# Decoder layer: causal attention, gated cross-attention mixing, top-2 expert feed-forward

A Trainium2 kernel in Tile, and a series of changes to it. Each change is traced through the code, then its result is given.

The kernel keeps x in two SBUF tiles `xs` and runs attention batch by batch over four quads of heads, with a second mixing stage and the router interleaved as a list of steps. For each unit of four batches, `count` turns the router's choices into slots, and `send` scatters each token's row, with its weights and token number, to its slot in the DRAM tile `table`, where every expert owns a region of 4096 rows. `plan` gives out 51 blocks of one expert each, 128 or 256 rows, in four rounds; each block loads its rows and its expert's weights by register offset, runs up, Gelu and down on PE and ScalarE, and scatter-adds the weighted result into `acc`. Partly filled last blocks are completed with zero rows from `send_pads`, and a closing DMA copies `acc` to `out`. Tile derives the semaphores from the accesses, less the pairs named in `tc.declare_no_dep`; in the block loop PE, ACT and SP keep the order of the code.

## The inputs

The reference program's inputs, by name, type and shape:

~~~text
x: float32 [16, 256, 256]
ctx_1024: float32 [16, 256, 256]
L0_attn_W_qkv: float32 [16, 256, 48]
L0_attn_W_out: float32 [16, 16, 256]
L0_xattn_ifgate_w: float32 [16, 768]
L0_xattn_ifgate_b: float32 [16]
L0_xattn_outnorm_w: float32 [256]
L0_ffn_router_w: float32 [256, 8]
L0_ffn_router_b: float32 [8]
L0_ffn_expert_up: float32 [8, 1024, 256]
L0_ffn_expert_down: float32 [8, 256, 1024]
~~~

## The kernel

This version passes the check below. Parts that the changes do not touch are left out, as marked.

~~~python
import math
from contextlib import ExitStack
import numpy as np
import concourse.bass as bass
import concourse.tile as tile
from concourse import mybir
from concourse.bass_utils import run_bass_kernel_spmd
from concourse.masks import make_identity
from concourse._compat import with_exitstack
F32 = mybir.dt.float32
I32 = mybir.dt.int32
SP, PE, ACT = mybir.EngineType.SP, mybir.EngineType.PE, mybir.EngineType.Activation
AF = mybir.ActivationFunctionType
ALU = mybir.AluOpType
AX = mybir.AxisListType
PSUM = bass.MemoryType.PSUM
P = 128
B, S, D = 16, 256, 256
NA, HA = 16, 16
NQ = NA // 4
NX, HX = 8, 32
E, FF = 8, 1024
SC = S // P
DC = D // P
FC = FF // P
GB = 8
UB = 4
TB = 256
HP = 32
PB = 3
UT = UB * SC
EARLY = 2
SUB = TB // P
REGION = B * S
TOKENS = B * S
ROW = D + E + 1
def halves(u):
    return (2 * u * UB * S - E * (P - 1)) // P + 1
HALF = [halves(1)]
PAIR = [(halves(2) - HALF[0] - E) // 2]
PAIR.append((halves(3) - HALF[0] - 2 * PAIR[0] - E) // 2)
PAIR.append((halves(4) - HALF[0] - 2 * sum(PAIR) - E) // 2)
HALF.append((2 * TOKENS + E * (P - 1)) // P - HALF[0] - 2 * sum(PAIR))
FIRST = HALF[0]
SECOND = FIRST + PAIR[0]
THIRD = SECOND + PAIR[1]
NBLK = THIRD + PAIR[2] + HALF[1]
GAP = 12
UPS = 3
AHEAD = 4
CAP = 15.0
LN_EPS = 1e-5
NORM_EPS = 1e-6
BACKEND_EPS = 5e-5
# ... lines 55 to 70 left out
):
    nc = tc.nc
    const = ctx.enter_context(tc.tile_pool(name="const", bufs=1))
    xpool = ctx.enter_context(tc.tile_pool(name="x", bufs=1))
    dram = ctx.enter_context(tc.tile_pool(name="dram", bufs=1, space=bass.MemoryType.DRAM))
    nc.scalar.preload_act_table_set("natural_log_exp_and_others")
    xs = []
    for g in range(B // GB):
        xg = xpool.tile([P, GB, SC, ROW], F32, tag=f"x{g}", name=f"x{g}")
        xs.append(xg)
    def load(b):
        nc.sync.dma_start(out=xs[b // GB][:, b % GB, :, :D], in_=x[b].rearrange("(c p) d -> p c d", p=P))
    def xtile(b, c):
        return xs[b // GB][:, b % GB, c, :D]
    ident = const.tile([P, P], F32, name="ident")
    make_identity(nc, ident)
    ones = const.tile([P, P], F32, name="ones")
    nc.gpsimd.memset(ones, 1.0)
    earlier = const.tile([P, P], F32, name="earlier")
# ... lines 90 to 92 left out
    mask_a = const.tile([P, SC, P], F32, name="mask_a")
# ... lines 94 to 98 left out
    gain = const.tile([P, D], F32, name="gain")
    wrout_sb = const.tile([P, DC, E], F32, name="wrout_sb")
    brout_sb = const.tile([P, E], F32, name="brout_sb")
    def counted(shape, pattern, base, by_partition, name):
        i = const.tile(shape, I32, name=f"{name}_i")
        nc.gpsimd.iota(i, pattern=pattern, base=base, channel_multiplier=by_partition)
        f = const.tile(shape, F32, name=name)
        nc.gpsimd.tensor_copy(f, i)
        return f
    regions = counted([P, E], [[REGION, E]], 0, 0, "regions")
    numbers = counted([P, SUB, E], [[P, SUB], [0, E]], 0, 1, "numbers")
    thresholds = counted([P, TOKENS // P], [[P, TOKENS // P]], 0, 0, "thresholds")
    blocks = counted([P, NBLK], [[1, NBLK]], 0, 0, "blocks")
    falling = counted([P, E], [[-1, E]], E, 0, "falling")
    token = counted([P, B * SC], [[P, B * SC]], 0, 1, "token")
    for g in range(B // GB):
        nc.gpsimd.tensor_copy(
            xs[g][:, :, :, D + E].rearrange("p b c -> p (b c)"), token[:, g * GB * SC : (g + 1) * GB * SC]
        )
    table = dram.tile([E * REGION + TB, ROW], F32, tag="table", name="table")
    acc = dram.tile([TOKENS + TB, D], F32, tag="acc", name="acc")
    free = const.tile([P, E], F32, name="free")
    nc.vector.tensor_copy(free, regions)
    given = const.tile([P, E], F32, name="given")
    nc.vector.memset(given, 0.0)
    def statistics(b, mv, rstd):
        for c in range(SC):
            st = lstm.tile([P, 6], F32, tag="st", name="st", bufs=4)
            nc.vector.bn_stats(st, xtile(b, c))
            nc.vector.bn_aggr(mv[:, c, :], st)
        nc.vector.tensor_scalar(rstd, mv[:, :, 1], LN_EPS, None, ALU.add)
        nc.scalar.activation(rstd, rstd, AF.Ln)
        nc.scalar.activation(rstd, rstd, AF.Exp, scale=-0.5)
    def normalized(xn, b, mv, rstd, engine=nc.gpsimd):
        for c in range(SC):
            engine.tensor_scalar(
                xn[:, c, :], xtile(b, c), mv[:, c, 0:1], rstd[:, c : c + 1], ALU.subtract, ALU.mult
            )
    def transposed(pool, src):
        ps = pool.tile([P, DC, S], F32, tag="t", name="ps_t")
        for dc in range(DC):
            for c in range(SC):
                nc.tensor.transpose(ps[:, dc, c * P : (c + 1) * P], src(c, dc), ident)
        return ps
    mixers = ExitStack()
    lstm = mixers.enter_context(tc.tile_pool(name="lstm", bufs=2))
    ps_t = ctx.enter_context(tc.tile_pool(name="ps_t", bufs=2, space=PSUM))
    attention = ExitStack()
    ps_p = attention.enter_context(tc.tile_pool(name="ps_p", bufs=3, space=PSUM))
    singles = []
    def bank(shape, name):
        if singles:
            return singles[0].tile(shape, F32, tag="s", name=name)
        ps = ps_p.tile([P, 2, 512], F32, tag="s", name=name)[:, 0, : math.prod(shape[1:])]
        if len(shape) == 3:
            return ps.rearrange("p (a b) -> p a b", a=shape[1])
        if len(shape) == 4:
            return ps.rearrange("p (a b c) -> p a b c", a=shape[1], b=shape[2])
        return ps
    def four(name):
        if singles:
            tiles = [singles[0].tile([P, 3 * P], F32, tag="s", name=name) for _ in range(4)]
            return tiles, [(slice(h, h + 1), t[:, None, :]) for h, t in enumerate(tiles)]
        pairs_ = [ps_p.tile([P, 2, 512], F32, tag="s", name=name)[:, :, : 3 * P] for _ in range(2)]
        return [p[:, h, :] for p in pairs_ for h in range(2)], [
            (slice(2 * j, 2 * j + 2), p) for j, p in enumerate(pairs_)
        ]
    att = attention.enter_context(tc.tile_pool(name="att", bufs=2, side="right"))
    big = attention.enter_context(tc.tile_pool(name="big", bufs=1, side="right"))
    extra = const.tile([P, 1], F32, name="extra")
    nc.vector.tensor_reduce(extra, ident.rearrange("p (g h) -> p g h", h=HP)[:, :, HA], AX.X, ALU.add)
    ks = []
    for i in range(2):
        kt = big.tile([P, NQ, S], F32, tag=f"kt{i}", name=f"kt{i}")
        nc.vector.tensor_copy(kt.rearrange("p q s -> p (q s)"), extra.to_broadcast([P, NQ * S]))
        ks.append(kt)
    wqk_in = lstm.tile([P, DC, 2 * NA * HA], F32, tag="mb", name="wqk_in")
    wv_sb = big.tile([P, DC, NA * HA], F32, tag="wv_sb", name="wv_sb")
    wout_sb = lstm.tile([P, 2, D], F32, tag="xn", name="wout_sb", bufs=3)
# ... lines 178 to 187 left out
    wqk_sb = big.tile([P, DC, NA, 2, HA], F32, tag="wqk_sb", name="wqk_sb")
# ... lines 189 to 194 left out
    for i in range(2):
        v = big.tile([P, SC, NA, HP], F32, tag=f"v{i}", name=f"v{i}")
# ... lines 197 to 199 left out
    for i in range(2):
        m = big.tile([P, SC, HP], F32, tag=f"mxs{i}", name=f"mxs{i}")
        nc.gpsimd.memset(m, 0.0)
        mxs.append(m)
    wq = const.tile([P, SC, NA], F32, name="wq")
    def output_sums():
        ps = ps_t.tile([P, D], F32, tag="t", name="ps_wsum")
        for c in range(2):
            nc.tensor.matmul(ps, lhsT=ones, rhs=wout_sb[:, c, :], start=c == 0, stop=c == 1)
        own = const.tile([P, P // NA], F32, name="own")
        nc.vector.tensor_reduce(own, ident.rearrange("p (i l) -> p i l", l=NA), AX.X, ALU.add)
        for c in range(SC):
            wsel = big.tile([P, NA, P // NA], F32, tag="wsel", name="wsel")
# ... lines 213 to 216 left out
            nc.vector.tensor_reduce(wq[:, c, :], wsel, AX.X, ALU.add)
    def step(f, *args):
        return lambda: f(*args)
    seq, quads = {}, {}
    def start1(b):
        mv = lstm.tile([P, SC, 2], F32, tag="mv1", name="mv1")
        rstd = lstm.tile([P, SC], F32, tag="rstd1", name="rstd1")
        statistics(b, mv, rstd)
        xn = lstm.tile([P, SC, D], F32, tag="xn", name="xn", bufs=3)
        normalized(xn, b, mv, rstd, nc.gpsimd if b else nc.vector)
        seq[b] = {"xn": xn}
    def turn1(b):
        xn = seq[b]["xn"]
        ps = transposed(ps_t, lambda c, dc: xn[:, c, dc * P : (dc + 1) * P])
        xnt = att.tile([P, DC, S], F32, tag="xnt", name="xnt", bufs=1)
        nc.scalar.copy(xnt, ps)
        seq[b]["xnt"] = xnt
    def project(b, half):
        xnt = seq[b]["xnt"]
        if half == 0:
            seq[b]["qt"] = att.tile([P, NQ, S], F32, tag="qt", name="qt")
        ps = ps_t.tile([P, 2, S], F32, tag="t", name="ps_qk")
# ... lines 239 to 255 left out
    def project_v(b):
        xnt = seq[b]["xnt"]
        ps = ps_t.tile([P, SC, D], F32, tag="t", name="ps_v")
        for c in range(SC):
            for dc in range(DC):
                nc.tensor.matmul(
                    ps[:, c, :], lhsT=xnt[:, dc, c * P : (c + 1) * P], rhs=wv_sb[:, dc, :],
                    start=dc == 0, stop=dc == DC - 1,
                )
        nc.scalar.copy(vs[b % 2][:, :, :, :HA], ps.rearrange("p c (n h) -> p c n h", n=NA))
    def rows(h):
        return slice(HP * h, HP * h + HP)
    def diagonals(p):
        for block in (p[:, :, :P], p[:, :, S:]):
            nc.gpsimd.affine_select(
                out=block, in_=block, compare_op=ALU.is_ge, fill=0.0, base=0,
                pattern=[[0, 4], [1, P]], channel_multiplier=-1,
            )
    def maxima(k):
        b, quad = divmod(k, NQ)
        qt, kt, mx = seq[b]["qt"], ks[b % 2], mxs[k % 2]
        ps = [ps_p.tile([P, 2, 512], F32, tag="s", name="ps_s") for _ in range(2)]
        def channels(h):
            return slice(HP * h, HP * h + HA)
        for h in range(4):
            nc.tensor.matmul(
                ps[h // 2][:, h % 2, P : P + S], lhsT=qt[channels(h), quad, P:], rhs=kt[channels(h), quad, :],
                start=True, stop=True,
            )
        for h in range(4):
            nc.tensor.matmul(
                ps[h // 2][:, h % 2, :P], lhsT=qt[channels(h), quad, :P], rhs=kt[channels(h), quad, :P],
                start=True, stop=True,
            )
        less = att.tile([P, 4, SC, P], F32, tag="less", name="less", bufs=1)
        off = att.tile([P, 4], F32, tag="off", name="off")
        for j, p in enumerate(ps):
            part = slice(2 * j, 2 * j + 2)
            nc.vector.tensor_tensor(
                less[:, part], mask_a[:, None].to_broadcast([P, 2, SC, P]),
                p.rearrange("p h (c k) -> p h c k", c=SC)[:, :, :, :P], ALU.subtract,
            )
            nc.vector.tensor_reduce(off[:, part], p[:, :, P:S], AX.X, ALU.max)
        nc.vector.tensor_reduce(mx[:, :, :4].rearrange("p c h -> p h c"), less, AX.X, ALU.min)
        nc.vector.scalar_tensor_tensor(mx[:, 1, :4], off, -1.0, mx[:, 1, :4], ALU.mult, ALU.min)
        rowed = att.tile([P, SC, HP], F32, tag="rowed", name="rowed")
        nc.vector.transpose(rowed.rearrange("p c i -> p (c i)"), mx.rearrange("p c i -> p (c i)"))
        extras = qt.rearrange("(h r) n s -> r h n s", h=4)[HA, :, quad]
        for b_ in range(P // HP):
            nc.sync.dma_start(
                out=extras.rearrange("h (c s) -> h c s", c=SC)[:, :, HP * b_ : HP * b_ + HP],
                in_=rowed[HP * b_ : HP * b_ + 4],
            )
        quads[k] = {}
    def weights(k):
        b, quad = divmod(k, NQ)
        kt, qt = ks[b % 2], seq[b]["qt"]
        p = att.tile([P, 4, 3 * P], F32, tag="p", name="p", bufs=PB)
# ... lines 314 to 326 left out
    def values(k):
        b, quad = divmod(k, NQ)
        p, v = quads[k]["p"], vs[b % 2]
        if quad == 0:
            seq[b]["avt"] = att.tile([P, NQ, S], F32, tag="avt", name="avt", bufs=1)
        pa = ps_t.tile([P, S], F32, tag="t", name="ps_av")
# ... lines 333 to 344 left out
    def by_token(b):
        avt = seq[b]["avt"]
        for c in range(SC):
            ps = ps_t.tile([P, NA, HP], F32, tag="t", name="ps_o")
# ... lines 349 to 353 left out
            rs = att.tile([P, NA], F32, tag="rs", name="rs")
# ... lines 355 to 361 left out
    def reorder(g):
        outs = {}
        def gather(c, h0):
            if h0 == 0:
                outs[c] = lstm.tile([P, P, HA], F32, tag="mb", name="o")
            ps = bank([P, P, 4], "ps_r")
            for h in range(4):
                nc.tensor.transpose(
                    ps[:, :, h], avs[g][:, c, h0 + h, :, :].rearrange("p b n -> p (b n)"), ident
                )
            nc.scalar.copy(outs[c][:, :, h0 : h0 + 4], ps)
# ... lines 373 to 386 left out
    wg = lstm.tile([P, 2 * DC, 2, HP], F32, tag="wg", name="wg", bufs=1)
    nc.gpsimd.memset(wg, 0.0)
    wg_in = lstm.tile([P, 3 * DC, 2 * NX], F32, tag="wg_in", name="wg_in", bufs=1)
# ... lines 390 to 394 left out
    bg = lstm.tile([P, 2], F32, tag="bg", name="bg", bufs=1)
    nc.gpsimd.memset(bg, 0.0)
    for j in range(UB):
        nc.sync.dma_start(out=bg[HP * j : HP * j + NX, :], in_=bgate.rearrange("(i n) -> n i", i=2))
    nc.vector.tensor_scalar(bg, bg, 2.0 / CAP, None, ALU.mult)
    less_cap = lstm.tile([P, 1], F32, tag="less_cap", name="less_cap", bufs=1)
    nc.gpsimd.memset(less_cap, -CAP)
    sumcol = lstm.tile([P, HP], F32, tag="sumcol", name="sumcol", bufs=1)
    nc.gpsimd.memset(sumcol, 0.0)
    nc.gpsimd.memset(sumcol[:, :1], 1.0)
    mix, unit = {}, {}
    def load2(b):
        cin = lstm.tile([P, SC, D], F32, tag="cin", name="cin", bufs=UB + 2)
        nc.sync.dma_start(out=cin, in_=cx[b].rearrange("(c p) d -> p c d", p=P))
        mix.setdefault(b, {})["cin"] = cin
    def quick(b):
        return nc.vector if b >= GB else nc.gpsimd
    def start2(b):
        mv = lstm.tile([P, SC, 2], F32, tag="mv2", name="mv2")
        rstd = lstm.tile([P, SC], F32, tag="rstd2", name="rstd2")
        statistics(b, mv, rstd)
        xn = lstm.tile([P, SC, D], F32, tag="xn", name="xn2", bufs=3)
        normalized(xn, b, mv, rstd, quick(b))
        mix.setdefault(b, {})["xn"] = xn
    def turn2(b):
        m = mix[b]
        m["qt"] = lstm.tile([P, DC, S], F32, tag="qt2", name="qt2", bufs=UB + 1)
        m["ct"] = lstm.tile([P, DC, S], F32, tag="ct2", name="ct2", bufs=UB + 1)
        ps = transposed(ps_t, lambda c, dc: m["cin"][:, c, dc * P : (dc + 1) * P])
        nc.vector.tensor_copy(m["ct"], ps)
        ps = transposed(ps_t, lambda c, dc: m["xn"][:, c, dc * P : (dc + 1) * P])
        nc.scalar.copy(m["qt"], ps)
    def gates(u):
        pg = ps_t.tile([P, 2, S], F32, tag="t", name="ps_g")
# ... lines 429 to 436 left out
        r = lstm.tile([P, 2, S], F32, tag="r", name="r", bufs=1)
# ... lines 438 to 444 left out
        cs = lstm.tile([P, S], F32, tag="cs", name="cs", bufs=1)
        nc.vector.tensor_tensor_scan(cs, ones[:, :1].to_broadcast([P, S]), nl, 0.0, ALU.mult, ALU.add)
        a = lstm.tile([P, S], F32, tag="a", name="a", bufs=1)
        nc.vector.scalar_tensor_tensor(a, r[:, 0, :], -2.0 * CAP, cs, ALU.mult, ALU.add)
        mm = lstm.tile([P, S], F32, tag="mm", name="mm", bufs=1)
        nc.vector.tensor_tensor_scan(mm, a, a, -3.0e38, ALU.max, ALU.max)
        unit[u] = a, cs, mm
    def gates_out(u):
        a, cs, mm = unit[u]
        scratch = dram.tile([UB, NX, S], F32, tag=f"mm{u}", name=f"mm{u}")
        for j in range(UB):
            nc.sync.dma_start(out=scratch[j], in_=mm[HP * j : HP * j + NX, :])
        nc.vector.tensor_tensor(cs, cs, mm, ALU.subtract)
        unit[u] = a, cs, scratch
    def gates_by_token(u):
        a, cs, scratch = unit[u]
        ps = ps_t.tile([P, 2, SC, P], F32, tag="t", name="ps_g2")
# ... lines 462 to 464 left out
        at = lstm.tile([P, SC, UB, NX], F32, tag="at", name="at")
        em = lstm.tile([P, SC, UB, NX], F32, tag="em", name="em")
# ... lines 467 to 471 left out
    def maxima2(b):
        mb = lstm.tile([P, NX, S], F32, tag="mb", name="mb")
        nc.sync.dma_start(out=mb, in_=unit[b // UB][2][b % UB].partition_broadcast(P))
        mix[b]["mb"] = mb
        mix[b]["d"], mix[b]["ht"] = {}, {}
    def decay(b, dc):
        at, mb = unit[b // UB][0], mix[b]["mb"]
        d = lstm.tile([P, 4, 3 * P], F32, tag="d", name="d", bufs=PB)
# ... lines 480 to 485 left out
        mix[b]["d"][dc] = d
    def scores2(b, dc):
        m, d = mix[b], mix[b]["d"][dc]
        ps, parts_ = four("ps_sc")
# ... lines 490 to 502 left out
    def values2(b, dc):
        m = mix[b]
        cin, d = m["cin"], m["d"].pop(dc)
        m["ht"][dc] = lstm.tile([P, 2, S], F32, tag="ht", name="ht", bufs=3)
        ps = ps_t.tile([P, 2, S], F32, tag="t", name="ps_h")
# ... lines 508 to 518 left out
    def finish(b):
        m, ht = mix[b], mix[b]["ht"]
        em = unit[b // UB][1]
        pd = ps_t.tile([P, SC, DC, P], F32, tag="t", name="ps_d")
        ps = ps_t.tile([P, SC, DC, P], F32, tag="t", name="ps_hn")
# ... lines 524 to 529 left out
        den = lstm.tile(shape, F32, tag="den", name="den")
# ... lines 531 to 537 left out
        sq = lstm.tile([P, SC * NX, HX], F32, tag="sq", name="sq", bufs=1)
        nc.scalar.activation(sq, flat, AF.Square)
        g = lstm.tile([P, SC * NX], F32, tag="g", name="g")
# ... lines 541 to 554 left out
    def layer3(b):
        u, j = divmod(b, UB)
        if j == 0:
            routed[u] = {
                "mv": lstm.tile([P, UT, 2], F32, tag="mv3", name="mv3"),
                "rstd": lstm.tile([P, UT], F32, tag="rstd3", name="rstd3"),
                "logit": lstm.tile([P, UT, E], F32, tag="logit", name="logit", bufs=1),
# ... lines 562 to 567 left out
        for other in added:
            tc.declare_no_dep(i.ins, other, reason="blocks given out before have none of these tokens")
    def scale3(b):
        u, j = divmod(b, UB)
        r = routed[u]
        for c in range(SC):
            i = SC * j + c
            quick(b).tensor_scalar(
                xtile(b, c), xtile(b, c), r["mv"][:, i, 0:1], r["rstd"][:, i : i + 1], ALU.subtract, ALU.mult
            )
    def turn3(b):
        ps = transposed(ps_t, lambda c, dc: xtile(b, c)[:, dc * P : (dc + 1) * P])
        xt = lstm.tile([P, DC, S], F32, tag="sq", name="xt3", bufs=1)
        nc.scalar.copy(xt, ps)
        routed[b // UB]["xt"] = xt
    def logits(b):
        u, j = divmod(b, UB)
        xt = routed[u]["xt"]
        if j == 0:
            routed[u]["rowed"] = lstm.tile([P, 2, S], F32, tag="r", name="rowed", bufs=1)
        ps = ps_t.tile([P, S], F32, tag="t", name="ps_l")
# ... lines 589 to 595 left out
    def logits_by_token(u):
        rowed, logit = routed[u]["rowed"], routed[u]["logit"]
        ps = ps_t.tile([P, SC, P], F32, tag="t", name="ps_lt")
# ... lines 599 to 606 left out
    def by_tile(t):
        return t[:, :, None].to_broadcast([P, UT, E])
    def by_expert(t):
        return t[:, None, :].to_broadcast([P, UT, E])
    def small(tag, shape=(P, UT, E), bufs=1):
        return lstm.tile(list(shape), F32, tag=tag, name=tag, bufs=bufs)
    def softmax3(u):
        logit = routed[u]["logit"]
        red = small("red", (P, UT))
        nc.vector.tensor_reduce(red, logit, AX.X, ALU.max)
        nc.vector.tensor_tensor(logit, logit, by_tile(red), ALU.subtract)
        nc.scalar.activation(logit, logit, AF.Exp)
    def choose(u):
# ... lines 620 to 625 left out
        chosen = lstm.tile([P, 2, UT, E], F32, tag="chosen", name="chosen", bufs=1)
# ... lines 627 to 644 left out
        number = small("number", (P, E))
        nc.vector.tensor_reduce(number, sel.rearrange("p t e -> p e t"), AX.X, ALU.add)
        routed[u].update(chosen=chosen, sel=sel, number=number)
    def count(u):
        r = routed[u]
        ps = ps_t.tile([P, UT + 1, E], F32, tag="t", name="ps_n")
        for k in range(UT):
            nc.tensor.matmul(
                ps[:, k:UT, :].rearrange("p t e -> p (t e)"), lhsT=ones if k else earlier,
                rhs=r["sel"][:, : UT - k, :].rearrange("p t e -> p (t e)"), start=k == 0, stop=k == UT - 1,
                skip_group_check=True,
            )
        nc.tensor.matmul(ps[:, UT, :], lhsT=ones, rhs=r["number"], start=True, stop=True, skip_group_check=True)
        slot = small("slot")
        nc.vector.tensor_tensor(slot, ps[:, :UT, :], by_expert(free), ALU.add)
        nc.vector.tensor_tensor(free, free, ps[:, UT, :], ALU.add)
        mine = lstm.tile([P, 2, UT, E], F32, tag="mine", name="mine", bufs=1)
        nc.vector.tensor_tensor(mine, r["chosen"], slot[:, None].to_broadcast([P, 2, UT, E]), ALU.mult)
        placef = small("placef", (P, 2, UT))
        nc.vector.tensor_reduce(placef, mine, AX.X, ALU.add)
        place = lstm.tile([P, 2, UT], I32, tag="place", name="place")
        nc.vector.tensor_copy(place, placef)
        r["place"] = place
    def send(place, row):
        i = nc.gpsimd.indirect_dma_start(
            out=table, out_offset=bass.IndirectOffsetOnAxis(ap=place, axis=0), in_=row, in_offset=None,
            bounds_check=E * REGION - 1, oob_is_err=False,
        )
        for other in sent:
            tc.declare_no_dep(i.ins, other, reason="the slots of any two rows differ")
        for other in fetched:
            tc.declare_no_dep(i.ins, other, reason="blocks given out before have no slot that was still free")
        sent.append(i.ins)
    def send_unit(u, c0, c1):
        g, t0 = divmod(u * UT, GB * SC)
        source = xs[g].rearrange("p b c r -> p (b c) r")
        for i in range(c0, c1):
            for k in range(2):
                send(routed[u]["place"][:, k, i : i + 1], source[:, t0 + i, :])
    plans, blk = {}, {}
    def plan(pool, ids, size, last=False):
        n, name = len(ids), f"p{ids[0]}"
        k = size // P
        def tile_(tag, shape, own=False):
            return pool.tile(list(shape), F32, tag=f"{tag}{name if own else ''}", name=tag, bufs=1)
        def count_over(have, cnt, nt):
            over = tile_("over", (P, E, TOKENS // P))[:, :, :nt]
            nc.vector.tensor_tensor(
                over, cnt[:, :, None].to_broadcast([P, E, nt]),
                thresholds[:, None, :nt].to_broadcast([P, E, nt]), ALU.is_gt,
            )
            nc.vector.tensor_reduce(have, over, AX.X, ALU.add)
        cnt, have = tile_("cnt", (P, E)), tile_("have", (P, E))
        nc.vector.tensor_tensor(cnt, free, regions, ALU.subtract)
        if not last:
            nc.vector.tensor_scalar(cnt, cnt, 0.5 - P, None, ALU.add)
        count_over(have, cnt, TOKENS // P)
        nc.vector.tensor_tensor(have, have, given, ALU.subtract)
        if k > 1:
            nc.vector.tensor_scalar(cnt, have, 0.5 - k, float(P) / k, ALU.add, ALU.mult)
            count_over(have, cnt, TOKENS // size)
        end, begin = tile_("end", (P, E)), tile_("begin", (P, E))
        nc.vector.tensor_tensor_scan(end, ones[:, :1].to_broadcast([P, E]), have, 0.0, ALU.mult, ALU.add)
        nc.vector.tensor_tensor(begin, end, have, ALU.subtract)
        shape = [P, n, E]
        one, tmp = tile_("one", shape, True), tile_("tmp", shape, True)
        at = blocks[:, :n, None].to_broadcast(shape)
        nc.vector.tensor_tensor(one, at, begin[:, None, :].to_broadcast(shape), ALU.is_ge)
        nc.vector.tensor_tensor(tmp, at, end[:, None, :].to_broadcast(shape), ALU.is_lt)
        nc.vector.tensor_tensor(one, one, tmp, ALU.mult)
        origin = tile_("origin", (P, E))
        nc.vector.scalar_tensor_tensor(origin, begin, -float(k), given, ALU.mult, ALU.add)
        nc.vector.scalar_tensor_tensor(origin, origin, float(P), regions, ALU.mult, ALU.add)
        which = tile_("which", (P, 2, n), True)
        nc.vector.tensor_tensor(tmp, one, falling[:, None, :].to_broadcast(shape), ALU.mult)
        nc.vector.tensor_reduce(which[:, 0, :], tmp, AX.X, ALU.add)
        nc.vector.tensor_tensor(tmp, one, origin[:, None, :].to_broadcast(shape), ALU.mult)
        nc.vector.tensor_reduce(which[:, 1, :], tmp, AX.X, ALU.add)
        nc.vector.scalar_tensor_tensor(which[:, 1, :], blocks[:, :n], float(size), which[:, 1, :], ALU.mult, ALU.add)
        if last:
            used = tile_("used", (P, n))
            nc.vector.tensor_reduce(used, one, AX.X, ALU.add)
            nc.vector.tensor_scalar(which[:, 1, :], which[:, 1, :], -float(E * REGION), None, ALU.add)
            nc.vector.tensor_tensor(which[:, 1, :], which[:, 1, :], used, ALU.mult)
            nc.vector.tensor_scalar(which[:, 1, :], which[:, 1, :], float(E * REGION), None, ALU.add)
        nc.vector.tensor_scalar(which[:, 0, :], which[:, 0, :], -1.0, float(E), ALU.mult, ALU.add)
        nc.vector.tensor_scalar(which[:, 0, :], which[:, 0, :], float(E - 1), None, ALU.min)
        whichi = pool.tile([P, 2, n], I32, tag=f"whichi{name}", name="whichi", bufs=1)
        nc.vector.tensor_copy(whichi, which)
        if not last:
            nc.vector.tensor_scalar(end, end, float(n), None, ALU.min)
            nc.vector.tensor_scalar(begin, begin, float(n), None, ALU.min)
            nc.vector.tensor_tensor(end, end, begin, ALU.subtract)
            nc.vector.scalar_tensor_tensor(given, end, float(k), given, ALU.mult, ALU.add)
        for i, b in enumerate(ids):
            plans[b] = one[:, i : i + 1, :], whichi[:1, :, i : i + 1], len(sent)
            blk[b] = {"n": k}
    def mixing(group, slow):
# ... lines 743 to 745 left out
        def pause(n):
            return [None] * (n if slow else 0)
# ... lines 748 to 777 left out
                17: [(gates, u + 1)],
            }
        second[n0 - 1] = [(gates_out, u + 1), (gates_by_token, u + 1)]
        end = [(4, finish), (2, values2)] if slow else [(2, values2), (3, finish)]
        lags = ((1, scores2), *end, (5, layer3), (7, scale3), (8, turn3), (9, logits))
        rest, outgoing, part = [], [], 0
        for i in range(n + 16):
            if i < n and halves[i][0] is not None:
                b, dc = halves[i]
                rest.append(step(decay, b, dc))
                if dc == DC - 1 and b + 1 < b1 and b + 1 != ready:
                    rest.append(step(maxima2, b + 1))
            for lag, f in lags:
                if not 0 <= i - lag < n or halves[i - lag][0] is None:
                    continue
                b, dc = halves[i - lag]
                if f in (scores2, values2):
                    rest.append(step(f, b, dc))
                elif dc == DC - 1:
                    rest.append(step(f, b))
                    if f is logits and (b + 1) % UB == 0:
                        v = b // UB
                        rest += pause(1) + [step(logits_by_token, v), step(softmax3, v)] + pause(1)
                        rest += [step(choose, v)] + pause(2) + [step(count, v)] + pause(1)
                        outgoing = [step(send_unit, v, c, c + 1) for c in range(UT)]
            for _ in range(min(2, len(outgoing))):
                rest.append(outgoing.pop(0))
                if not outgoing:
                    rest += [step(f, *args) for f, *args in plans_of[v]]
                    part = part or len(rest)
            rest += [step(*x) for x in second.get(i, [])]
            if i == n0 - 1:
                rest.append(step(maxima2, ready))
        return first, rest[:part], rest[part:]
    avs = {}
    def attend_next(k):
        b, quad = divmod(k, NQ)
        if k < B * NQ:
            maxima(k)
        if b + 1 < B:
            if quad == 0:
                turn1(b + 1)
            elif quad < NQ - 1:
                project(b + 1, quad - 1)
        if 0 <= k - 2 < B * NQ:
            weights(k - 2)
        if 0 <= k - 4 < B * NQ:
            done, part = divmod(k - 4, NQ)
            if done % GB == 0 and part == 0:
                avs[done // GB] = big.tile([P, SC, HA, GB, NA], F32, tag="av", name="av")
            values(k - 4)
        if b + 1 < B and quad == NQ - 1:
            project_v(b + 1)
        if 0 <= k - 4 < B * NQ and part == NQ - 1:
            by_token(done)
        if quad == NQ - 2 and b + 2 < B:
            start1(b + 2)
# ... lines 835 to 841 left out
    nc.vector.tensor_scalar(gain, gain, 1.0, None, ALU.add)
    k0 = GB * NQ + 4
    last = B * NQ + 4
    def take(steps):
        f = steps.pop(0)
        if f is not None:
            f()
    def take_evenly(steps, done, total):
        while steps and (all_steps - len(steps)) * total < all_steps * done:
            take(steps)
    for k in range(k0):
        attend_next(k)
    tail = NBLK - THIRD
    pairs = [THIRD + (2 * i + 1) * tail // (2 * PAIR[2]) for i in range(PAIR[2])]
    rests = [i for i in range(THIRD, NBLK) if i not in pairs]
    late = []
    plans_of = [
        [(lambda: plan(lstm, list(range(FIRST)), P),)],
        [(lambda: plan(moe, list(range(FIRST, SECOND)), TB),)],
        [(lambda: plan(moe, list(range(SECOND, THIRD)), TB),), (lambda: make_pads(),)],
        [
            (lambda: send_pads(),), (lambda: plan(moe, pairs, TB),), (lambda: plan(moe, rests, P, True),),
            (lambda: make_room(),),
        ],
    ]
    gathers, spreads = reorder(0)
    first, rest, end = mixing(0, False)
    steps, kept = gathers + spreads + first + rest, end
    all_steps = len(steps)
    for k in range(k0, last):
        attend_next(k)
# ... lines 873 to 877 left out
    singles.append(ctx.enter_context(tc.tile_pool(name="ps_s", bufs=6, space=PSUM)))
    moe = ctx.enter_context(tc.tile_pool(name="moe", bufs=2, side="right", reuse_waits="tile"))
    unused = []
    def make_pads():
        pad = moe.tile([P, SUB, ROW], F32, tag="pad", name="pad", bufs=1)
        unused.append(pad)
        nc.gpsimd.memset(pad, 0.0)
        nc.vector.tensor_scalar(pad[:, :, D + E], numbers[:, :, 0], float(TOKENS), None, ALU.add)
        i = nc.sync.dma_start(out=acc[TOKENS:].rearrange("(c p) d -> p c d", p=P), in_=pad[:, :, :D])
        for other in added:
            tc.declare_no_dep(i.ins, other, reason="full blocks have no unused slots")
        i = nc.sync.dma_start(out=table[E * REGION :].rearrange("(c p) d -> p c d", p=P), in_=pad)
        for other in sent + fetched:
            tc.declare_no_dep(i.ins, other, reason="these rows are behind all regions")
    def send_pads():
        ends = moe.tile([P, E], F32, tag="ends", name="ends", bufs=1)
        nc.vector.tensor_scalar(ends, regions, float(REGION), None, ALU.add)
        padf = moe.tile([P, E], F32, tag="padf", name="padf", bufs=1)
        nc.vector.tensor_tensor(padf, numbers[:, 0, :], free, ALU.add)
        beyond = moe.tile([P, E], F32, tag="beyond", name="beyond", bufs=1)
        nc.vector.tensor_tensor(beyond, padf, ends, ALU.is_ge)
        nc.vector.scalar_tensor_tensor(padf, beyond, 1e6, padf, ALU.mult, ALU.add)
        padi = moe.tile([P, E], I32, tag="padi", name="padi", bufs=1)
        nc.vector.tensor_copy(padi, padf)
        for e in range(E):
            send(padi[:, e : e + 1], unused[0][:, 0, :])
    def load_rows(i):
        n = blk[i]["n"]
        s = nc.values_load(plans[i][1][:, 1], engines=[SP], min_val=0, max_val=E * REGION)
        r = moe.tile([P, SUB, ROW], F32, tag="rows", name="rows")
        f = nc.sync.dma_start(out=r[:, :n], in_=table[bass.ds(s, n * P)].rearrange("(c p) d -> p c d", p=P))
        for other in sent[plans[i][2] :]:
            tc.declare_no_dep(f.ins, other, reason="the block's slots were taken when it was given out")
        fetched.append(f.ins)
        blk[i]["r"] = r
    def load_up(i):
        e = nc.values_load(plans[i][1][:, 0], engines=[SP], min_val=0, max_val=E - 1)
        pool = late[0] if i >= THIRD else moe
        up = pool.tile([P, DC, FF], F32, tag="up", name="up", bufs=UPS if pool is moe else AHEAD + 1)
        nc.sync.dma_start(out=up, in_=wup[bass.ds(e, 1)].rearrange("o p c f -> p (o c) f"))
        blk[i].update(up=up, e=e)
    def load_down(i):
        pool = late[0] if i >= THIRD else moe
        down = pool.tile([P, FC, D], F32, tag="down", name="down")
        nc.sync.dma_start(out=down, in_=wdown[bass.ds(blk[i]["e"], 1)].rearrange("o p c d -> p (o c) d"))
        blk[i]["down"] = down
    def turn_block(i):
        m = blk[i]
        n, r = m["n"], m["r"]
        ps = ps_t.tile([P, DC, n * P], F32, tag="t", name="ps_r")
        for dc in range(DC):
            for c in range(n):
                nc.tensor.transpose(ps[:, dc, c * P : (c + 1) * P], r[:, c, dc * P : (dc + 1) * P], ident)
        xt = moe.tile([P, DC, TB], F32, tag="xt", name="xt")
        nc.vector.tensor_copy(xt[:, :, : n * P], ps)
        w = moe.tile([P, SUB, E], F32, tag="w", name="w", bufs=1)
        nc.vector.tensor_tensor(w[:, :n], r[:, :n, D : D + E], plans[i][0].to_broadcast([P, n, E]), ALU.mult)
        wt = moe.tile([P, SUB], F32, tag="wt", name="wt", bufs=6)
        nc.vector.tensor_reduce(wt[:, :n], w[:, :n], AX.X, ALU.add)
        to = moe.tile([P, SUB], I32, tag="to", name="to", bufs=6)
        nc.vector.tensor_copy(to[:, :n], r[:, :n, D + E])
        h = moe.tile([P, FC * TB], F32, tag="h", name="h")
        m.update(xt=xt, wt=wt, to=to, h=h[:, : FC * n * P].rearrange("p (f t) -> p f t", f=FC))
    def up_part(i, part, direct):
        m = blk[i]
        t = m["n"] * P
        k = 2 * TB // t
        ps = bank([P, k, t], "ps_u")
        for j in range(k):
            f = part * k + j
            for dc in range(DC):
                nc.tensor.matmul(
                    ps[:, j, :], lhsT=m["up"][:, dc, f * P : (f + 1) * P], rhs=m["xt"][:, dc, :t],
                    start=dc == 0, stop=dc == DC - 1,
                )
        h = m["h"][:, part * k : (part + 1) * k, :]
        if direct:
            nc.scalar.activation(h, ps, AF.Gelu)
        else:
            nc.vector.tensor_copy(h, ps)
    def gelu_block(i):
        h = blk[i]["h"].rearrange("p f t -> p (f t)")
        nc.scalar.activation(h, h, AF.Gelu)
    def down_part(i, c):
        m = blk[i]
        ps = bank([P, D], "ps_d")
        for f in range(FC):
            nc.tensor.matmul(
                ps, lhsT=m["h"][:, f, c * P : (c + 1) * P], rhs=m["down"][:, f, :], start=f == 0, stop=f == FC - 1
            )
        y = moe.tile([P, D], F32, tag="y", name="y", bufs=4)
        nc.vector.tensor_scalar(y, ps, m["wt"][:, c : c + 1], None, ALU.mult)
        a = nc.gpsimd.indirect_dma_start(
            out=acc, out_offset=bass.IndirectOffsetOnAxis(ap=m["to"][:, c : c + 1], axis=0),
            in_=y, in_offset=None, bounds_check=TOKENS + TB - 1, oob_is_err=True, compute_op=ALU.add,
        )
        if c:
            tc.declare_no_dep(a.ins, added[-1], reason="the tokens of an expert's slots differ")
        added.append(a.ins)
    def make_room():
        mixers.close()
        late.append(ctx.enter_context(tc.tile_pool(name="late", bufs=AHEAD + 1, reuse_waits="tile")))
    first, rest, end = mixing(1, True)
    start = spreads + first
    begin = []
    while kept or start:
        begin += start[:1] + kept[:1]
        start, kept = start[1:], kept[1:]
    parts = [(0, FIRST - 6, begin), (FIRST - 6, SECOND - 3, rest), (SECOND - 3, THIRD - 3, end)]
    def size(i0, i1):
        return sum(1 if i < FIRST else 2 for i in range(i0, i1))
    with tc.manual_schedule(engines={PE, ACT, SP}):
        for i in range(2):
            load_rows(i)
            load_up(i)
        load_down(0)
        for _ in range(2 * (len(spreads) + 3)):
            take(parts[0][2])
        turn_block(0)
        ups = downs = THIRD
        for i in range(NBLK + 1):
            direct = i >= THIRD - 2
            work = []
            if i + 2 < NBLK:
                load_rows(i + 2)
            if i + 2 >= THIRD:
                while ups < min(i + AHEAD + 1, NBLK):
                    load_up(ups)
                    ups += 1
                while downs < min(i + AHEAD, NBLK):
                    load_down(downs)
                    downs += 1
            if i - 1 >= 0 and not blk[i - 1].get("direct"):
                gelu_block(i - 1)
                if i < THIRD - 2:
                    nc.scalar.preload_act_table_set("natural_log_exp_and_others")
            if i < NBLK:
                blk[i]["direct"] = direct
                work += [step(up_part, i, part, direct) for part in range(2 * blk[i]["n"])]
            if i + 2 < THIRD:
                work.append(step(load_up, i + 2))
            if i + 1 < NBLK:
                work.append(step(turn_block, i + 1))
            if i >= 1:
                work += [step(down_part, i - 1, c) for c in range(blk[i - 1]["n"])]
            i0, i1, steps = next((x for x in parts if x[0] <= i < x[1]), (0, 1, []))
            if i == i0:
                all_steps = len(steps)
            for j, f in enumerate(work):
                f()
                if j:
                    over = size(i0, i) * len(work) + size(i, i + 1) * (j + 1)
                    take_evenly(steps, over, size(i0, i1) * len(work))
            if i + 1 < THIRD:
                load_down(i + 1)
    nc.sync.dma_start(out=out.rearrange("b s d -> (b s) d"), in_=acc[:TOKENS])
def kernel(
    x, ctx_1024, L0_attn_W_qkv, L0_attn_W_out, L0_xattn_ifgate_w, L0_xattn_ifgate_b, L0_xattn_outnorm_w,
    L0_ffn_router_w, L0_ffn_router_b, L0_ffn_expert_up, L0_ffn_expert_down,
):
    import concourse.bacc as bacc
    wqkv = np.asarray(L0_attn_W_qkv).reshape(NA, DC, P, 3, HA).transpose(2, 1, 3, 0, 4)
    wgate = np.asarray(L0_xattn_ifgate_w).reshape(2 * NX, 3 * DC, P).transpose(2, 1, 0)
    wup = np.asarray(L0_ffn_expert_up).reshape(E, FF, DC, P).transpose(0, 3, 2, 1)
    wdown = np.asarray(L0_ffn_expert_down).reshape(E, D, FC, P).transpose(0, 3, 2, 1)
    arrays = {
        "x": x,
        "ctx": ctx_1024,
        "wqkv": wqkv.reshape(P, DC, 3 * NA * HA),
        "wout": L0_attn_W_out,
        "wgate": wgate,
        "bgate": L0_xattn_ifgate_b,
        "onorm": L0_xattn_outnorm_w,
        "wrout": L0_ffn_router_w,
        "brout": L0_ffn_router_b,
        "wup": wup,
        "wdown": wdown,
    }
    arrays = {f"in_{k}": np.ascontiguousarray(v) for k, v in arrays.items()}
    nc = bacc.Bacc("TRN2", target_bir_lowering=False, num_devices=1)
    args = [
        nc.dram_tensor(k, v.shape, mybir.dt.from_np(v.dtype), kind="ExternalInput").ap() for k, v in arrays.items()
    ]
    args.append(nc.dram_tensor("out_x", (B, S, D), F32, kind="ExternalOutput").ap())
    with tile.TileContext(nc) as tc:
        decoder_layer(tc, *args)
    r = run_bass_kernel_spmd(nc, [arrays], core_ids=[0])
    return r.results[0]["out_x"]
~~~

## The check

Each version is built for the chip and then run in the instruction-level simulator with its race detector on. The run must end, and the outputs must be finite and agree with the reference within bounds. A version can fail by a data race (a PSUM bank conflict among them), a semaphore race, a deadlock, NaN or inf, wrong values, a read of memory that it has not written, or a refusal by the build. The simulator fills memory that was never written with NaN and refuses most reads of bytes that still belong to an earlier tile. Tile gives a tile its slot at its first write; tiles of one tag take their slots in the order in which the code first writes them, while other ready work may be reordered; a deadlock over slots is found when the kernel is built.

## Change 1, to the kernel above

~~~diff
--- before.py
+++ after.py
@@ -882,10 +882,7 @@
         pad = moe.tile([P, SUB, ROW], F32, tag="pad", name="pad", bufs=1)
         unused.append(pad)
         nc.gpsimd.memset(pad, 0.0)
-        nc.vector.tensor_scalar(pad[:, :, D + E], numbers[:, :, 0], float(TOKENS), None, ALU.add)
-        i = nc.sync.dma_start(out=acc[TOKENS:].rearrange("(c p) d -> p c d", p=P), in_=pad[:, :, :D])
-        for other in added:
-            tc.declare_no_dep(i.ins, other, reason="full blocks have no unused slots")
+        nc.vector.tensor_copy(pad[:, :, D + E], numbers[:, :, 0])
         i = nc.sync.dma_start(out=table[E * REGION :].rearrange("(c p) d -> p c d", p=P), in_=pad)
         for other in sent + fetched:
             tc.declare_no_dep(i.ins, other, reason="these rows are behind all regions")
~~~

The change gives the rows of `pad` the token numbers 0 to 255 instead of numbers from `TOKENS` up, and drops the write of zeros to `acc[TOKENS:]`. Two things are to be checked: whether the tokens in `to` differ among all rows of one expert's block, padding included, and whether every padding row adds exactly zero to the row of `acc` that it names.

`numbers` holds p + 128c, so `send_pads` puts a row with token p, 0 to 127, at slot `free` + p of each expert. In `count` the `ones` matmuls for k of 1 and up add the totals of earlier tiles, so tile 0, tokens 0 to 127, takes the first slots of a region, at most 128. The experts share 8192 rows, 1024 each on average. With 128 rows, an eighth of that, a partial block already starts at slot 128 or beyond, and its real tokens are 128 or higher. An unused block reads 128 rows at `E * REGION`, tokens 0 to 127 once each. With such counts the indices within one scatter are unique, as the Trainium skill's page "DMA: Bandwidth & Descriptors" asks.

A padding row is zero except in column `D + E`. Its columns `D : D + E` make `w` and `wt` 0, so `y` is a finite value times 0. Blocks with padding have one `c`, so `if c:` never exempts their add from earlier adds. Rows of `acc` from `TOKENS` up are no longer named.

Verdict: it passes the check.

Result: the version passed the check.

## Change 2, on top of change 1

~~~diff
--- before.py
+++ after.py
@@ -47,6 +47,7 @@
 NBLK = THIRD + PAIR[2] + HALF[1]
 GAP = 12
 UPS = 3
+SPARE = 3
 AHEAD = 4
 CAP = 15.0
 LN_EPS = 1e-5
@@ -116,10 +117,11 @@
             xs[g][:, :, :, D + E].rearrange("p b c -> p (b c)"), token[:, g * GB * SC : (g + 1) * GB * SC]
         )
     table = dram.tile([E * REGION + TB, ROW], F32, tag="table", name="table")
-    acc = dram.tile([TOKENS + TB, D], F32, tag="acc", name="acc")
+    acc = out.rearrange("b s d -> (b s) d")
     free = const.tile([P, E], F32, name="free")
     nc.vector.tensor_copy(free, regions)
     given = const.tile([P, E], F32, name="given")
+    turn = const.tile([P, E], F32, name="turn")
     nc.vector.memset(given, 0.0)
     def statistics(b, mv, rstd):
         for c in range(SC):
@@ -657,6 +659,17 @@
         nc.tensor.matmul(ps[:, UT, :], lhsT=ones, rhs=r["number"], start=True, stop=True, skip_group_check=True)
         slot = small("slot")
         nc.vector.tensor_tensor(slot, ps[:, :UT, :], by_expert(free), ALU.add)
+        if u == 0:
+            nc.tensor.matmul(
+                ps[:, 0, :], lhsT=ones, rhs=r["sel"][:, 0, :], start=True, stop=True, skip_group_check=True
+            )
+            others = small("others", (P, E))
+            nc.vector.tensor_tensor(turn, slot[:, 0, :], regions, ALU.subtract)
+            nc.vector.tensor_tensor(others, numbers[:, 0, :], turn, ALU.subtract)
+            nc.vector.tensor_tensor(turn, turn, ps[:, 0, :], ALU.subtract)
+            nc.vector.scalar_tensor_tensor(turn, turn, float(P), others, ALU.add, ALU.subtract)
+            nc.vector.tensor_tensor(turn, turn, r["sel"][:, 0, :], ALU.mult)
+            nc.vector.tensor_tensor(turn, turn, others, ALU.add)
         nc.vector.tensor_tensor(free, free, ps[:, UT, :], ALU.add)
         mine = lstm.tile([P, 2, UT, E], F32, tag="mine", name="mine", bufs=1)
         nc.vector.tensor_tensor(mine, r["chosen"], slot[:, None].to_broadcast([P, 2, UT, E]), ALU.mult)
@@ -890,7 +903,7 @@
         ends = moe.tile([P, E], F32, tag="ends", name="ends", bufs=1)
         nc.vector.tensor_scalar(ends, regions, float(REGION), None, ALU.add)
         padf = moe.tile([P, E], F32, tag="padf", name="padf", bufs=1)
-        nc.vector.tensor_tensor(padf, numbers[:, 0, :], free, ALU.add)
+        nc.vector.tensor_tensor(padf, turn, free, ALU.add)
         beyond = moe.tile([P, E], F32, tag="beyond", name="beyond", bufs=1)
         nc.vector.tensor_tensor(beyond, padf, ends, ALU.is_ge)
         nc.vector.scalar_tensor_tensor(padf, beyond, 1e6, padf, ALU.mult, ALU.add)
@@ -966,7 +979,7 @@
         nc.vector.tensor_scalar(y, ps, m["wt"][:, c : c + 1], None, ALU.mult)
         a = nc.gpsimd.indirect_dma_start(
             out=acc, out_offset=bass.IndirectOffsetOnAxis(ap=m["to"][:, c : c + 1], axis=0),
-            in_=y, in_offset=None, bounds_check=TOKENS + TB - 1, oob_is_err=True, compute_op=ALU.add,
+            in_=y, in_offset=None, bounds_check=TOKENS - 1, oob_is_err=True, compute_op=ALU.add,
         )
         if c:
             tc.declare_no_dep(a.ins, added[-1], reason="the tokens of an expert's slots differ")
@@ -992,28 +1005,29 @@
             take(parts[0][2])
         turn_block(0)
         ups = downs = THIRD
-        for i in range(NBLK + 1):
+        most = NBLK - SPARE
+        for i in range(most + 1):
             direct = i >= THIRD - 2
             work = []
-            if i + 2 < NBLK:
+            if i + 2 < most:
                 load_rows(i + 2)
             if i + 2 >= THIRD:
-                while ups < min(i + AHEAD + 1, NBLK):
+                while ups < min(i + AHEAD + 1, most):
                     load_up(ups)
                     ups += 1
-                while downs < min(i + AHEAD, NBLK):
+                while downs < min(i + AHEAD, most):
                     load_down(downs)
                     downs += 1
             if i - 1 >= 0 and not blk[i - 1].get("direct"):
                 gelu_block(i - 1)
                 if i < THIRD - 2:
                     nc.scalar.preload_act_table_set("natural_log_exp_and_others")
-            if i < NBLK:
+            if i < most:
                 blk[i]["direct"] = direct
                 work += [step(up_part, i, part, direct) for part in range(2 * blk[i]["n"])]
             if i + 2 < THIRD:
                 work.append(step(load_up, i + 2))
-            if i + 1 < NBLK:
+            if i + 1 < most:
                 work.append(step(turn_block, i + 1))
             if i >= 1:
                 work += [step(down_part, i - 1, c) for c in range(blk[i - 1]["n"])]
@@ -1027,7 +1041,17 @@
                     take_evenly(steps, over, size(i0, i1) * len(work))
             if i + 1 < THIRD:
                 load_down(i + 1)
-    nc.sync.dma_start(out=out.rearrange("b s d -> (b s) d"), in_=acc[:TOKENS])
+    start = nc.values_load(plans[most][1][:, 1], min_val=0, max_val=E * REGION)
+    with tc.If(start < E * REGION):
+        for i in range(most, NBLK):
+            load_rows(i)
+            load_up(i)
+            load_down(i)
+            turn_block(i)
+            for part in range(2 * blk[i]["n"]):
+                up_part(i, part, True)
+            for c in range(blk[i]["n"]):
+                down_part(i, c)
 def kernel(
     x, ctx_1024, L0_attn_W_qkv, L0_attn_W_out, L0_xattn_ifgate_w, L0_xattn_ifgate_b, L0_xattn_outnorm_w,
     L0_ffn_router_w, L0_ffn_router_b, L0_ffn_expert_up, L0_ffn_expert_down,
~~~

The change makes `acc` a view of `out`, removes the closing copy, reorders the padding tokens through `turn`, and runs the last `SPARE` blocks only under `tc.If`. Two things are to be checked: whether the scatter-adds into `out` come after the `layer3` writes of the same rows, and whether no block from `most` on holds rows when block `most` starts at `E * REGION`.

`acc` is now `out.rearrange("b s d -> (b s) d")`, so `down_part` adds straight into `out`. The only exemption it declares is `tc.declare_no_dep(a.ins, added[-1]`, for the second half of one block. Its order behind earlier writes of the same rows stays.

`tail` is still 51 - 21 = 30, so `pairs` is 21 + (2i + 1) * 30 // 16: 22, 26, 30, 34, 37, 41, 45, 49. `most` is 48. Block 48 belongs to `rests`, with 20 of them before it, and block 50 is the last; block 49 lies between them and belongs to `pairs`. `PAIR[2]` is sized so that all 8 pair blocks are full: at least 57 full halves, less 33 given, less 8 odd ones, make 16.

The earlier blocks and the pairs cover 49 halves, so block 48 is used only if the experts need 70 or more, that is 768 or more empty slots of at most 1016. With fewer, block 48 starts at `E * REGION`, the body is skipped, and the 256 real rows of block 49 are never added.

Verdict: it gives wrong values.

Result: the version gave wrong values.

~~~text
output 0 (16, 256, 256): relative error 2.575e-02 (under 2e-2 is asked for); farthest at (14, 121, 104): 2.2851550579071045 for 3.732633352279663
~~~

## Change 3, to the kernel above

~~~diff
--- before.py
+++ after.py
@@ -407,8 +407,8 @@
         cin = lstm.tile([P, SC, D], F32, tag="cin", name="cin", bufs=UB + 2)
         nc.sync.dma_start(out=cin, in_=cx[b].rearrange("(c p) d -> p c d", p=P))
         mix.setdefault(b, {})["cin"] = cin
-    def quick(b):
-        return nc.vector if b >= GB else nc.gpsimd
+    def quick(b, first=UB):
+        return nc.vector if b >= first else nc.gpsimd
     def start2(b):
         mv = lstm.tile([P, SC, 2], F32, tag="mv2", name="mv2")
         rstd = lstm.tile([P, SC], F32, tag="rstd2", name="rstd2")
~~~

The change makes `quick` return `nc.vector` from batch `UB` on instead of from batch `GB`, so the normalizing instructions of `start2` and `scale3` for batches 4 to 7 run on another engine. Two things are to be checked: whether the in-place write of `xtile` in `scale3` stays ordered with `layer3`, `turn3` and the sends, and whether the `xn` slots are still released without a cycle of waits.

`scale3` rewrites `xtile(b, c)` in place, two instructions a batch, and its step has lag 7, after `layer3` at 5 and before `turn3` at 8. The unit's sends follow `count`, which follows `logits` at 9. Tile takes its edges from the accesses to `xs[g]` and sets a semaphore between whichever engines are involved. The exemptions in `layer3` name `added`, and those in `send` name `sent` and `fetched`; `scale3` is in none of these lists. The transposes and the scatters therefore wait for the Vector write. Its tensor and both `[P, 1]` scalars start at partition 0, so no second quadrant is involved.

Tag `xn` has `bufs=3`. The first write of a `start2` tile is the `tensor_scalar` in `normalized`, at a place in the code that the engine does not move. Its slot is freed by PE transposes of an earlier tile, which need that tile's rows and a `ps_t` bank. Vector is outside `engines={PE, ACT, SP}`, so a write still without a slot is not queued ahead of `nc.vector.tensor_copy(m["ct"], ps)`, which frees such a bank. No wait leads back.

Verdict: it passes the check.

Result: the version passed the check.
